# A change to a kernel

A Trainium2 kernel in raw Bass. Each change is traced through the code before it is run; then its result is given, and at the end why.

## The inputs

From the reference program:

~~~python
kernel_name = 'mk_vit_tower_d1_tok_img256_r4_30f2f9'
~~~

The reference program's inputs, by name, type and shape:

~~~text
x: float32 [4, 64, 64, 64]
L0_tok_qkv_w: float32 [192, 64]
L0_tok_qkv_b: float32 [192]
L0_tok_proj_w: float32 [64, 64]
L0_tok_proj_b: float32 [64]
L0_attn_W_dbc: float32 [64, 48]
L0_attn_W_dt: float32 [16, 64]
L0_attn_b_dt: float32 [64]
L0_attn_A_log: float32 [64, 16]
L0_attn_D: float32 [64]
L0_ffn_router_w: float32 [32, 64]
L0_ffn_router_b: float32 [32]
L0_ffn_W1: float32 [32, 64, 16]
L0_ffn_b1: float32 [32, 16]
L0_ffn_W2: float32 [32, 16, 64]
L0_ffn_b2: float32 [32, 64]
~~~

## The kernel

This version passes the check below. Parts that the changes do not touch are left out, as marked.

~~~python
from contextlib import ExitStack
import concourse.bass as bass
from concourse import mybir
F32 = mybir.dt.float32
I32 = mybir.dt.int32
BF16 = mybir.dt.bfloat16
ALU = mybir.AluOpType
ACT = mybir.ActivationFunctionType
AX = mybir.AxisListType
P = 128
C = 64
NH, HD = 8, 8
SIDE = 64
L = SIDE * SIDE
BATCH = 4
HALVES = 2
SLOTS = BATCH * L // P
# ... lines 18 to 20 left out
NS = 16
RANK = 16
NE, HID = 32, 16
# ... lines 24 to 27 left out
TAIL = 64
BLK = 504
BLOCKS = (L - TAIL) // BLK
# ... lines 31 to 42 left out
K_END = K_WIN + 2
def vit_layer(nc, x, qkv_w, qkv_b, proj_w, proj_b, w_dbc, w_dt, b_dt, a_log, d_skip,
              router_w, router_b, w1, b1, w2, b2, consts, out):
    ctx = ExitStack()
    with ctx:
        def sb(name, shape, dt=F32):
            return ctx.enter_context(nc.sbuf_tensor(name, shape, dt))
        def sem(name):
            return ctx.enter_context(nc.semaphore(name))
        psum = ctx.enter_context(nc.psum_tensor("psum", [P, 8, 512], F32))
        banks = [psum[:, i, :] for i in range(8)]
        kc = sb("kc", [P, K_END])
        h_all = sb("h_all", [P, SLOTS, C])
# ... lines 56 to 62 left out
        bias_col = sb("bias_col", [P, 1])
# ... lines 64 to 66 left out
        d_col = sb("d_col", [P, 1])
        a_neg = sb("a_neg", [P, NS])
# ... lines 69 to 74 left out
        moe = dict(w1x=sb("w1x", [P, NE, HID]), w2x=sb("w2x", [P, 4, C]), b1c=sb("b1c", [P, 4]),
                   b2p=sb("b2p", [96, C], BF16), b2r=sb("b2r", [96, C]), rw=sb("rw", [NE, 2, C]),
                   rwx=sb("rwx", [P, 2, NE]), rb_row=sb("rb_row", [P, NE]))
        with ExitStack() as stages:
            work = stages.enter_context(nc.sbuf_tensor("work", [P, 9168], F32))
# ... lines 80 to 141 left out
            with nc.Block() as block:
                @block.sync
                def _(sp):
                    sp.dma_start(kc[:, :], consts).then_inc(kc_in, 16)
# ... lines 146 to 156 left out
                    rw, rb_row, b1c, b2r, w1x, w2x = (moe[n] for n in ("rw", "rb_row", "b1c", "b2r", "w1x", "w2x"))
# ... lines 158 to 160 left out
                    sp.dma_start(rb_row[:, :], router_b.partition_broadcast(P)).then_inc(moe_in, 16)
# ... lines 162 to 166 left out
                    for d in range(2):
                        sp.dma_start(w1x[64 * d:64 * d + 64, :, :], w1.rearrange("e d h -> d e h")).then_inc(moe_in, 16)
                    sp.dma_start(w2x[:, :, :], w2.rearrange("(g e) h d -> (e h) g d", g=4)).then_inc(moe_in, 16)
# ... lines 170 to 177 left out
                def _(act):
# ... lines 179 to 187 left out
                    for n in range(0, 8, 2):
                        copy_x(act, act.activation, n, ACT.Copy).then_inc(x_even, 1)
                    act.wait_ge(bias_ready, 1)
                    for m in range(32):
                        dst, psum_in, bias, scale = copy_qk(act, m, m % 2)
                        act.activation(dst, psum_in, ACT.Identity, bias=bias, scale=scale).then_inc(qk_act, 1)
                        if m in TURN_AT:
                            copy_x(act, act.activation, TURN_AT[m], ACT.Copy).then_inc(x_even, 1)
                        if m == 20:
                            act.wait_ge(scan_in, 16 * 9)
                            act.activation(a_neg[:, :], a_neg[:, :], ACT.Exp).then_inc(a_done, 1)
# ... lines 199 to 202 left out
                def _(pool):
# ... lines 204 to 213 left out
                    for qk in range(2):
                        for eta in range(2):
# ... lines 216 to 222 left out
                            pool.tensor_tensor(dst[0], part(w_qkv_t), trig(K_COSR), ALU.mult).then_inc(rot_made, 1)
                            pool.tensor_tensor(dst[1], part(w_swap), trig(K_SINR), ALU.mult).then_inc(rot_made, 1)
# ... lines 225 to 233 left out
                            pool.sem_inc(rot_ready, 1)
# ... lines 235 to 247 left out
                def _(pe):
# ... lines 249 to 272 left out
                    pe.transpose(banks[2][:, P + C:2 * P], praw[:, :, :], kc[0:C, 0:C]).then_inc(wt_done, 1)
# ... lines 274 to 319 left out
                def _(dve):
# ... lines 321 to 339 left out
                    for qk in range(2):
                        rb_cos = psum[:, 1, 16 * qk + 16:16 * qk + 24]
                        dve.tensor_scalar(rb_cos, kc[:, K_COSC:K_COSC + 8], bqk[:, qk:qk + 1],
                                          SCALE if qk == 0 else 1.0, ALU.mult, ALU.mult).then_inc(prep, 1)
                    for qk in range(2):
                        rb_cos = psum[:, 1, 16 * qk + 16:16 * qk + 24]
                        dve.wait_ge(prep, 4 + qk)
                        dve.scalar_tensor_tensor(rbias[:, qk, :], kc[:, K_SINC:K_SINC + 8], bqk_swap[:, qk:qk + 1], rb_cos,
                                                 ALU.mult, ALU.add).then_inc(prep, 1)
                    dve.wait_ge(prep, 7)
                    dve.sem_inc(bias_ready, 1)
# ... lines 351 to 361 left out
                    for r in range(2):
                        q = slice(64 * r, 64 * r + 64)
                        dve.scalar_tensor_tensor(w_out[q, r, C:P], w_mean[q, :].broadcast_to([C, C]), 1.0 / C,
                                                 banks[2][q, 3 * C:4 * C], ALU.mult, ALU.add).then_inc(w_out_set, 1)
                    dve.wait_ge(bias_done, 1)
                    dve.tensor_copy(bias_col[:, :], banks[3][:, C:C + 1])
                    dve.tensor_reduce(nmean[:, :], banks[3][:, 0:C], AX.X, ALU.add, negate=True).then_inc(mean_done, 1)
                    dve.wait_ge(mean_done, 1)
                    dve.scalar_tensor_tensor(bias_c[:, :], nmean[:, :].broadcast_to([P, C]), 1.0 / C, banks[3][:, 0:C],
                                             ALU.mult, ALU.add).then_inc(mean_done, 1)
                    for m in range(32):
                        dst, psum_in, bias, scale = copy_qk(dve, m, 1 - m % 2)
                        dve.tensor_scalar(dst, psum_in, scale, bias, ALU.mult, ALU.add).then_inc(qk_dve, 1)
# ... lines 375 to 379 left out
                        if m == 24:
# ... lines 381 to 386 left out
                            dve.tensor_scalar(a_neg[:, :], a_neg[:, :], -1.0, None, ALU.mult).then_inc(a_done, 1)
# ... lines 388 to 408 left out
def mask_qk(pool, t, i):
    kc, raw = t["kc"], t["raw"]
# ... lines 411 to 417 left out
def attention(t, sem, take):
    kc, h_all, xT, qkT, u_all, banks, psum = (t[n] for n in ("kc", "h_all", "xT", "qkT", "u_all", "banks", "psum"))
# ... lines 420 to 451 left out
    def live(i, lag):
        return 0 <= i - lag < QUADS
    def first(i, lag=0):
        return i - lag <= 0
    def run_sp(sp, ahead):
        def body(i, par):
            if live(i, -1) and i >= 1:
                sp.wait_ge(k_masked, i)
                sp.wait_ge(q_masked, i)
                fetch_qk(sp, t, i + 1)
            if live(i, 0) and i >= 1:
                sp.wait_ge(v_done, i * 2)
                fetch_x(sp, t, i)
        steps(sp, body, ahead)
    def run_pool(pool, ahead):
        pool.memset(mhalf[:, :], -0.5).then_inc(power_set, 1)
        pool.wait_ge(power_set, 1)
        def body(i, par):
            if live(i, 3):
                pool.wait_ge(var_done, i - 2)
                pool.tensor_tensor(rstd[:, :], var[:, :], mhalf[:, :], ALU.pow).then_inc(rstd_done, 1)
                pool.wait_ge(rstd_done, i - 2)
                if not first(i, 3):
                    pool.wait_ge(u_turned, i - 3)
                pool.tensor_tensor(xh[:, :, :], xc[:, 1 - par, :, :],
                                   rstd[:, :].unsqueeze(2).broadcast_to([P, 4, C]), ALU.mult
                                   ).then_inc(xh_done, 1)
            if live(i, 2):
                pool.wait_ge(xc_done, i - 1)
                pool.tensor_tensor(xc[:, par, :, :], xc[:, par, :, :],
                                   bias_c[:, :].unsqueeze(1).broadcast_to([P, 4, C]), ALU.add).then_inc(xc_biased, 1)
                pool.wait_ge(xc_biased, i - 1)
                if not first(i, 2):
                    pool.wait_ge(ssum_done, i - 2)
                pool.tensor_tensor(sq[:, :, :], xc[:, par, :, :], xc[:, par, :, :], ALU.mult
                                   ).then_inc(sq_done, 1)
            if live(i, -2) and i >= -1:
                pool.wait_ge(qk_staged[par], (i + 2) // 2 * 128 + 128)
                pool.wait_ge(scores_done, i * 4 + 8)
                mask_qk(pool, t, i + 2)
        steps(pool, body, ahead)
    def run_pe(pe, ahead):
# ... lines 494 to 571 left out
        def body(i, par):
            if live(i, -1):
                scores(i + 1)
            if live(i, 4):
                turn_u(i - 4, i)
            if live(i, 0):
                turn(i, 1)
            if live(i, 1):
                turn_o(i - 1)
            if live(i, 0):
                products(i, par, 0)
                products(i, par, 1)
            if live(i, -1):
                values(i + 1)
            if live(i, 1):
                project(i - 1)
            if live(i, -1):
                turn(i + 1, 0)
        steps(pe, body, ahead)
    def run_act(act, ahead, amid):
        def exps(i, f):
            act.wait_ge(low_done, i * 2 + (f + 1))
            act.activation(prob[:, f], prob[:, f], ACT.Exp).then_inc(prob_done, 1)
        def copy_t(i, f):
            for half in range(2):
# ... lines 597 to 599 left out
                act.activation(prob_t[:, f, 4 * half:4 * half + 4, :].rearrange("p j q -> p (j q)"),
                               banks[4 + half][:, :], ACT.Copy).then_inc(prob_t_done, 1)
# ... lines 602 to 610 left out
        def copy_o(i):
# ... lines 612 to 614 left out
            act.activation(o_t[:, :], banks[7][:, 0:2 * P], ACT.Copy).then_inc(o_copied, 1)
        projected = banks[7].rearrange("p (s o d) -> p s o d", s=4, o=2)
        act.wait_ge(ones_set, 2)
        def body(i, par):
            if live(i, 4):
                act.wait_ge(u_turned, i - 3)
                j = i - 4
                at = ORDER[j] // 2 * 512 + ORDER[j] % 2 * 32
                act.activation(raster(u_all, at), banks[6][:, 0:256].rearrange(
                    "p (k r x) -> p k r x", k=2, r=8), ACT.Copy).then_inc(u_copied, 1)
            if live(i, 0):
                copy_t(i, 1)
            if live(i, 1):
                copy_o(i - 1)
            amid(i)
            if live(i, -1):
                exps(i + 1, 0)
                copy_v(i + 1, 1 - par)
                exps(i + 1, 1)
                copy_t(i + 1, 0)
            if live(i, 1):
                act.wait_ge(proj_done, i)
                if not first(i, 2):
                    act.wait_ge(xh_done, i - 2)
                act.activation(xc[:, 1 - par, :, :], projected[:, :, 1, :], ACT.Copy).then_inc(xc_done, 1)
                act.activation(h_all[:, bass.ds(ORDER[i - 1] * 4, 4), :], projected[:, :, 0, :], ACT.Copy
                               ).then_inc(h_done, 1)
        steps(act, body, ahead)
    def run_dve(dve, ahead):
# ... lines 644 to 662 left out
        def body(i, par):
            if live(i, -1):
                lower(i + 1, 0)
                lower(i + 1, 1)
            if live(i, 0):
                normalise(i)
            if live(i, 2):
                dve.wait_ge(sq_done, i - 1)
                dve.tensor_reduce(ssum[:, :], sq[:, :, :], AX.X, ALU.add).then_inc(ssum_done, 1)
                dve.wait_ge(ssum_done, i - 1)
                dve.tensor_scalar(var[:, :], ssum[:, :], 1.0 / C, LN_EPS, ALU.mult, ALU.add
                                  ).then_inc(var_done, 1)
# ... lines 675 to 677 left out
def raster(arr, at):
    a = arr[:, bass.ds(at, 7 * SIDE + 32)]
    return bass.AP(tensor=a.tensor, offset=a.offset, ap=[list(a.ap[0]), [16, 2], [SIDE, 8], [1, 16]],
                   dep_tracking_offset=a.dep_tracking_offset)
def carve(work, start=0):
# ... lines 683 to 694 left out
def both_stages(nc, block, ctx, t, work):
    w1x, w2x, b1c, b2p, b2r, rwx, rb_row, rw = (
        t[n] for n in ("w1x", "w2x", "b1c", "b2p", "b2r", "rwx", "rb_row", "rw"))
    kc, psum, u, y, du, later, w_delta, wd, b_col, d_col, bias_col, a_neg = (
        t[n] for n in ("kc", "psum", "u", "y", "du", "later", "w_delta", "wd", "b_col", "d_col", "bias_col", "a_neg"))
    ident = kc[:, K_IDENT:K_IDENT + P]
    def sb(name, shape, dt=F32):
        return ctx.enter_context(nc.sbuf_tensor(name, shape, dt))
    def sem(name):
        return ctx.enter_context(nc.semaphore(name))
# ... lines 705 to 708 left out
    STEP = 1024
    CH = HALVES * L // STEP
# ... lines 711 to 713 left out
    eps = sb("eps", [P, 1])
    alive = sb("alive", [P, 2 * NS])
    alive_n = sb("alive_n", [1, 2 * NS + 1], I32)
    a_n = sb("a_n", [P, 1])
    RING = 3
# ... lines 719 to 725 stand in the diff
    CHUNK = ((0, 3), (0, 2), (0, 1), (1, 3), (1, 2), (0, 0), (1, 1), (1, 0))
    Z_BANK = (0, 2, 0, 5, 2, 0, 5, 2)
    WIDE_BANK = (7, 5, 6, 7, 5, 6, 7, 5)
    wide = flat[:, 0:2 * NS * P].rearrange("p (n a t) -> p n a t", a=2, t=TAIL)
# ... lines 730 to 733 left out
    u_tail, later_tail, du_tail, y_tail = (
        buf[:, :].rearrange("p (a t) -> p a t", a=2)[:, :, L - TAIL:L] for buf in (u, later, du, y))
    def chunk(k):
        return CHUNK[k][0] * L + CHUNK[k][1] * STEP
# ... lines 738 to 751 left out
    delta_done, suffix_done, du_pool = sem("delta_done"), sem("suffix_done"), sem("du_pool")
    rmin_done, alive_done, count_done, flag_done = sem("rmin_done"), sem("alive_done"), sem("count_done"), sem("flag_done")
    wide_set, tail_bc = sem("wide_set"), sem("tail_bc")
    tail_cum, tail_ln, tail_rec = sem("tail_cum"), sem("tail_ln"), sem("tail_rec")
    tail_du, tail_term, tail_sum, tail_gain = sem("tail_du"), sem("tail_term"), sem("tail_sum"), sem("tail_gain")
    tail_prod, tail_acc, tail_y, y_tail_set = sem("tail_prod"), sem("tail_acc"), sem("tail_y"), sem("y_tail_set")
    y_set, w_zeroed, w_made, rep_staged = sem("y_set"), sem("w_zeroed"), sem("w_made"), sem("rep_staged")
    b_done, c_done, cum_done, lnc_done, rec_done = (
# ... lines 760 to 765 stand in the diff
        eng.wait_ge(flag_done, 2)
        def load(n):
            return eng.value_load(alive_n[0:1, n:n + 1], min_val=0, max_val=P)
        return [(load(n), load(n + NS)) for n in range(SLOW)], load(2 * NS)
    def skip(eng, mine, have, n):
        if not (isinstance(have, int) and have == 0):
            eng.wait_ge(mine[-1], have)
        for s in mine:
            eng.sem_inc(s, n)
    def rest(eng, mine, some, start, full, near, none=lambda states: None):
        with eng.If(some > 0):
            with eng.Fori(SLOW, NS) as n:
# ... lines 778 to 780 left out
                with eng.If(is_far > 0):
                    full(n)
                with eng.Else():
                    with eng.If(is_near > 0):
                        skip(eng, mine, n * BLOCKS, BLOCKS - 1)
# ... lines 786 to 798 left out
    def _(pe):
        def z(k):
            pe.wait_ge(u_copied, QUADS if CHUNK[k][0] else QUADS // 2)
            if k in (2, 4, 5, 6, 7):
                pe.wait_ge(delta_done, {2: 1, 4: 2, 5: 3, 6: 4, 7: 5}[k])
# ... lines 804 to 807 left out
        def spread(p):
            if 3 <= p < 7:
                pe.wait_ge(tail_term, p - 2)
            if p == 7:
                pe.wait_ge(tail_gain, 1)
            pe.matmul(psum[:, WIDE_BANK[p], :], same[:, :], flat[:, p * PIECE:p * PIECE + PIECE],
                      start=True, stop=True).then_inc(tail_bc, 1)
# ... lines 815 to 826 left out
        pe.transpose(psum[:, 7, 0:NE], rw[:, :, :], kc[0:NE, 0:NE]).then_inc(rw_turned, 1)
# ... lines 828 to 838 left out
        pe.wait_ge(delta_done, 7)
        for p in range(1, 3):
            spread(p)
        alive_of, some = flags(pe)
        for p in range(3, 8):
            spread(p)
        def body(q, blk, wb, wc):
            if not (isinstance(q, int) and q == 0):
                pe.wait_ge(term_done, q)
            else:
                pe.wait_ge(delta_done, CH)
                pe.wait_ge(w_made, 8)
            for k, w, done in ((0, wb, b_done), (2, wc, c_done)):
                if k == 2 and not (isinstance(q, int) and q == 0):
                    pe.wait_ge(out_done, q)
                for half in range(HALVES):
                    m = pe.matmul(psum[:, k + half, 0:BLK], w[:, :],
                                  u[:, half * L + blk * BLK:half * L + blk * BLK + BLK], start=True, stop=True)
                m.then_inc(done, 1)
# ... lines 858 to 862 left out
        mine = (b_done, c_done)
# ... lines 864 to 891 left out
    def _(act):
        def below(k):
            act.wait_ge(z_done, k + 1)
            b = Z_BANK[k]
            act.activation(tmp(k), psum[:, b:b + 2, :].rearrange("p b n -> p (b n)"), ACT.Relu,
                           bias=knee_b[:, 0:1], scale=-1.0).then_inc(below_done, 1)
        def grown(k):
            act.wait_ge(below_done, k + 1)
            act.activation(tmp(k), tmp(k), ACT.Exp, scale=-1.0, bias=knee[:, 0:1]).then_inc(e_done, 1)
        def logged(k):
            act.wait_ge(e_done, k + 1)
            act.activation(tmp(k), tmp(k), ACT.Ln, bias=1.0).then_inc(ln_done, 1)
# ... lines 904 to 929 left out
        for m in range(2):
            k = slice(m * 1024, m * 1024 + 1024)
            act.wait_ge(tail_arg, m + 1)
            act.activation(tail_a[:, k], tail_a[:, k], ACT.Exp).then_inc(tail_cum, 1)
            act.wait_ge(tail_cum, m + 1)
            act.activation(tail_b[:, k], tail_a[:, k], ACT.Ln, bias=eps[:, 0:1]).then_inc(tail_ln, 1)
        for k in range(7, CH):
# ... lines 937 to 940 left out
        act.activation(tail_b[:, :], tail_b[:, :], ACT.Exp, scale=-1.0).then_inc(tail_rec, 1)
        def exponent(q, blk, r, scale):
            if isinstance(q, int) and q == 0:
                act.wait_ge(suffix_done, CH)
                act.wait_ge(tail_bc, 2)
            if isinstance(q, int) and q == 1:
                act.wait_ge(tail_bc, 6)
            if not (isinstance(q, int) and q < RING):
                act.wait_ge(ratio_done, q - (RING - 1))
                act.wait_ge(sum_done, q - (RING - 2))
            act.activation(cums[r], block_of(later, blk), ACT.Exp, scale=scale).then_inc(cum_done, 1)
        def logarithm(q, r):
            act.wait_ge(cum_done, q + 1)
            if isinstance(q, int) and q == 0:
# ... lines 955 to 969 stand in the diff
            for k in range(BLOCKS):
                if k < BLOCKS - 1:
                    exponent(q + (k + 1), k + 1, (r + k + 1) % RING, scale)
# ... lines 973 to 1004 stand in the diff
                skip(act, mine, BLOCKS + 1, BLOCKS - 1)
            with act.Else():
                skip(act, mine, BLOCKS, BLOCKS)
# ... lines 1008 to 1014 stand in the diff
    @block.gpsimd
    def _(pool):
        pool.memset(ones[:, :], 1.0).then_inc(const_set, 1)
        pool.memset(eps[:, :], SCAN_EPS).then_inc(const_set, 1)
# ... lines 1019 to 1031 left out
        pool.tensor_copy(b2p[:, :], b2r[:, :]).then_inc(b2_split, 1)
        pool.wait_ge(b2_split, 1)
        done = 1
        for j in range(1, 3):
            for k in range(j, 3):
                q = slice(32 * k, 32 * k + 32)
                pool.tensor_tensor(b2r[q, :], b2r[q, :], b2p[q, :], ALU.subtract).then_inc(b2_split, 1)
                done += 1
                pool.wait_ge(b2_split, done)
                pool.tensor_copy(b2p[q, :], b2r[q, :]).then_inc(b2_split, 1)
# ... lines 1042 to 1048 left out
        pool.memset(later[:, L - 1:L], 0.0).then_inc(last_set, 1)
        pool.memset(later[:, 2 * L - 1:2 * L], 0.0).then_inc(last_set, 1)
# ... lines 1051 to 1055 left out
        def tail_argument(m):
# ... lines 1057 to 1059 left out
            pool.tensor_tensor(tail_a[:, m * 1024:m * 1024 + 1024].rearrange("p (n a t) -> p n a t", a=2, t=TAIL),
                               a_neg[:, m * 8:m * 8 + 8].unsqueeze(2).unsqueeze(3).broadcast_to(wide_t),
                               later_tail.unsqueeze(1).broadcast_to(wide_t), ALU.mult).then_inc(tail_arg, 1)
        def times_u(k):
            pool.wait_ge(suffix_done, k + 1)
            pool.tensor_tensor(du[:, part(k)], du[:, part(k)], u[:, part(k)], ALU.mult).then_inc(du_pool, 1)
        def tail_times(j):
            pool.wait_ge(tail_ln, j // 2 + 1)
            pool.wait_ge(du_pool, 4)
            pool.tensor_tensor(tail_a[:, piece(j)].rearrange("p (n a t) -> p n a t", a=2, t=TAIL),
                               tail_a[:, piece(j)].rearrange("p (n a t) -> p n a t", a=2, t=TAIL),
                               du_tail.unsqueeze(1).broadcast_to([P, 4, 2, TAIL]), ALU.mult).then_inc(tail_du, 1)
# ... lines 1072 to 1082 left out
        mine = (duc_done, y_added)
        alive_of, some = flags(pool)
        times_u(6)
        times_u(7)
        def duc(q, blk, r):
            pool.wait_ge(lnc_done, q + 1)
            pool.wait_ge(du_pool, CH)
# ... lines 1090 to 1099 stand in the diff
            pool.tensor_tensor(tail_a[:, piece(j)], tail_a[:, piece(j)], tail_b[:, piece(j)], ALU.mult
# ... lines 1101 to 1122 stand in the diff
            for k in range(BLOCKS - 1):
                duc(BLOCKS + k + 1, k + 1, (BLOCKS + k + 1) % RING)
                add(BLOCKS + k, k)
            add(2 * BLOCKS - 1, BLOCKS - 1)
        with pool.Else():
            with pool.If(alive_of[1][1] > 0):
                duc(BLOCKS, BLOCKS - 1, BLOCKS % RING)
                kept_back()
                add(BLOCKS, BLOCKS - 1)
                pool.wait_ge(duc_done, BLOCKS + 1)
# ... lines 1133 to 1138 stand in the diff
                pool.wait_ge(s, n * BLOCKS)
            pool.wait_ge(tail_y, n * 2 + 1)
            pool.tensor_copy(a_n[:, :], a_neg[:, bass.ds(n, 1)]).then_inc(rep_staged, 1)
            pool.wait_ge(rep_staged, n * 5 + 1)
# ... lines 1143 to 1148 left out
        def full(n):
            for k in range(BLOCKS):
                duc(n * BLOCKS + k, k, k % RING)
                add(n * BLOCKS + k, k)
        def near(n):
            duc(n * BLOCKS + (BLOCKS - 1), BLOCKS - 1, (BLOCKS - 1) % RING)
            add(n * BLOCKS + (BLOCKS - 1), BLOCKS - 1)
        pool.sem_inc(rep_staged, SLOW * 5)
        rest(pool, mine, some, start, full, near)
    @block.vector
    def _(dve):
        dve.memset(knee[:, :], KNEE).then_inc(knee_set, 1)
        dve.memset(rwx[:, :, :], 0.0).then_inc(rwx_zeroed, 1)
        dve.tensor_scalar(knee_b[:, :], b_col[:, :], -1.0, KNEE, ALU.mult, ALU.add).then_inc(knee_set, 1)
        def delta(k):
# ... lines 1164 to 1167 left out
            dve.scalar_tensor_tensor(du[:, part(k)], psum[:, b:b + 2, :].rearrange("p b n -> p (b n)"), b_col[:, 0:1],
                                     tmp(k), ALU.add, ALU.max).then_inc(delta_done, 1)
        def suffix(k):
            dve.wait_ge(delta_done, k + 1)
# ... lines 1172 to 1174 left out
            first = 0.0
            if CHUNK[k][1] < 3:
                dve.wait_ge(suffix_done, ahead_of(k) + 1)
                first = later[:, chunk(k) + STEP - 1:chunk(k) + STEP]
            dve.tensor_tensor_scan(backwards(later, at - 1, n), unit.to_broadcast([P, n]), backwards(du, at, n),
                                   first, ALU.mult, ALU.add).then_inc(suffix_done, 1)
        def tail_times_b(j):
            dve.wait_ge(tail_bc, j + 1)
# ... lines 1183 to 1191 left out
        def tail_times_c(j):
            dve.wait_ge(tail_bc, j + 5)
            dve.wait_ge(tail_rec, 1)
            dve.tensor_tensor(tail_b[:, piece(j)], tail_b[:, piece(j)], psum[:, WIDE_BANK[j + 4], :], ALU.mult
                              ).then_inc(tail_gain, 1)
# ... lines 1197 to 1208 left out
        dve.memset(segments.rearrange("p (r t) -> p r t", t=TAIL)[:, :, 0], 0.0).then_inc(seg_set, 1)
        for k in range(1, 3):
            delta(k)
            suffix(k)
        dve.tensor_tensor(wide[:, :, 0], u_tail[:, 0].unsqueeze(1).broadcast_to([P, 2 * NS, TAIL]),
# ... lines 1214 to 1220 stand in the diff
            dve.tensor_scalar(low[:, m:m + 1], later[:, last:last + 1], later[:, L + last:L + last + 1], None,
                              ALU.min).then_inc(rmin_done, 1)
        dve.wait_ge(rmin_done, 2)
        dve.tensor_tensor(decay, a_neg[:, :].unsqueeze(1).broadcast_to([P, 2, NS]),
                          low.unsqueeze(2).broadcast_to([P, 2, NS]), ALU.mult).then_inc(rmin_done, 1)
# ... lines 1226 to 1232 left out
        for b in range(2):
            q = slice(64 * b, 64 * b + 64)
            dve.tensor_copy(rwx[q, b, :], psum[q, 7, 0:NE]).then_inc(rw_read, 1)
# ... lines 1236 to 1248 left out
        suffix(7)
        tail_times_b(2)
        tail_times_b(3)
        for j in range(4):
# ... lines 1253 to 1259 stand in the diff
            dve.tensor_tensor(a, a, psum[:, 0:2, 0:BLK], ALU.mult).then_inc(term_done, 1)
            dve.wait_ge(term_done, q + 1)
            for half in range(HALVES):
                first = 0.0 if fresh else cums[(r - 1) % RING][:, half, BLK - 1:BLK]
# ... lines 1264 to 1311 stand in the diff
            dve.wait_ge(rep_staged, n * 5 + 5)
        def full(n):
            whole(n * BLOCKS)
            carry(n, (BLOCKS - 1) % RING)
        def near(n):
            body(n * BLOCKS + (BLOCKS - 1), (BLOCKS - 1) % RING, True)
            carry(n, (BLOCKS - 1) % RING)
        rest(dve, mine, some, start, full, near, lambda states: dve.sem_inc(tail_y, 2 * states))
        dve.wait_ge(tail_acc, 1)
        dve.wait_ge(tail_y, 2 * NS + 1)
        dve.tensor_copy(y_tail, carried).then_inc(y_tail_set, 1)
        dve.wait_ge(y_tail_set, 1)
        dve.tensor_tensor(y_tail, y_tail, psum[:, 7, 0:P].rearrange("p (a t) -> p a t", a=2), ALU.add
# ... lines 1325 to 1328 left out
def store_quad(eng, out, src, i, done, parts=(0, 1, 2, 3)):
    at = i // 2 * 512 + i % 2 * 32 + i // 16 * L
    flat = out.rearrange("b t d -> (b t) d")
    for n in parts:
        k, b2 = n // 2, n % 2
        a = flat[bass.ds(at + (k * 16 + b2 * L), 1), :]
        dst = bass.AP(tensor=a.tensor, offset=a.offset, ap=[[SIDE * C, 8], [C, 16], [1, C]],
# ... lines 1336 to 1343 stand in the diff
    def sem(name):
        return ctx.enter_context(nc.semaphore(name))
# ... lines 1346 to 1351 stand in the diff
    sq = sb("m_sq", [P, 4, C])
    ssum = sb("m_ssum", [P, 4])
    var = sb("m_var", [P, 4])
# ... lines 1355 to 1362 left out
    mark = sb("mark", [P, 4, 3, NE], BF16)
    mark_t = sb("mark_t", [96, 2, 2 * P], BF16)
    hid = sb("hid", [P, 4, 4 * P])
# ... lines 1366 to 1371 stand in the diff
    x_turned, x_copied, logits_done, lg_done = sem("m_x_turned"), sem("m_x_copied"), sem("logits_done"), sem("lg_done")
    best_done, eq_done, rank_done, chosen = sem("best_done"), sem("eq_done"), sem("rank_done"), sem("chosen")
    mark_turned, mark_act, mark_dve = sem("mark_turned"), sem("mark_act"), sem("mark_dve")
# ... lines 1375 to 1382 left out
    def steps(eng, body):
        for i in range(-2, LAST + 1):
            body(i)
    def live(i, lag):
        return not isinstance(i, int) or 0 <= i - lag < QUADS
    def first(i, lag=0):
        return isinstance(i, int) and i - lag <= 0
    with nc.Block() as block:
# ... lines 1391 to 1394 left out
                store_quad(sp, out, out_st[:, i % 2], i, stored[i % 2], (0, 1) if i == QUADS - 1 else (0, 1, 2, 3))
            for par in range(2):
                sp.wait_ge(stored[par], QUADS // 2 * 64)
# ... lines 1398 to 1408 stand in the diff
                pool.tensor_tensor(sq[:, :, :], xc[:, :, :], xc[:, :, :], ALU.mult).then_inc(sq_done, 1)
                pool.wait_ge(var_done, i + 1)
                pool.tensor_tensor(rstd[:, :], var[:, :], mhalf[:, :], ALU.pow).then_inc(rstd_done, 1)
                pool.wait_ge(rstd_done, i + 1)
                if not first(i):
                    pool.wait_ge(x_turned, i)
                pool.tensor_tensor(xh[:, :, :], xc[:, :, :], rstd[:, :].unsqueeze(2).broadcast_to([P, 4, C]),
                                   ALU.mult).then_inc(xh_done, 1)
            steps(pool, body)
        @block.tensor
        def _(pe):
# ... lines 1420 to 1424 left out
            def x_part(i, g, b, start):
                q = slice(64 * b, 64 * b + 64)
                for c in range(2):
                    m = pe.matmul(psum[64 * c:64 * c + 64, HID_BANK[g], 256 * b:256 * b + 256],
                                  w1x[q, g * 8 + 4 * c:g * 8 + 4 * c + 4, :],
# ... lines 1430 to 1432 left out
            def body(i):
# ... lines 1434 to 1468 left out
                if live(i, -1):
                    pe.wait_ge(y_staged, i + 2)
# ... lines 1471 to 1476 left out
                    m.then_inc(y_turned, 1)
# ... lines 1478 to 1484 left out
                if live(i, 1):
                    pe.wait_ge(x_copied, i)
                    for k in range(2):
                        m = pe.matmul(psum[:, 1, 256 + k * 2 * NE:256 + k * 2 * NE + 2 * NE], x_t[:, (i - 1) % 2, k, :],
                                      rwx[:, :, :], start=True, stop=True, skip_group_check=True)
                    m.then_inc(logits_done, 1)
                if live(i, 2):
                    for b in range(2):
                        pe.matmul(psum[64 * b:64 * b + 64, 6, 0:256], b2p[:, :], mark_t[:, b, :],
                                  start=True, stop=False, skip_group_check=True)
                    for g in OUT_ORDER:
# ... lines 1496 to 1499 left out
                        for b in range(2):
                            m = pe.matmul(psum[64 * b:64 * b + 64, 6, 0:256], w2x[:, g, :],
# ... lines 1502 to 1505 left out
            steps(pe, body)
        @block.scalar
        def _(act):
            def relu(i, g):
# ... lines 1510 to 1518 stand in the diff
                    act.activation(mark_t[:, 0, :], psum[0:96, 2, 0:256], ACT.Copy).then_inc(mark_act, 1)
                if live(i, 1):
                    act.wait_ge(x_turned, i)
                    act.activation(x_t[:, (i - 1) % 2, :, :].rearrange("p k t -> p (k t)"), psum[:, 1, 0:256], ACT.Copy
                                   ).then_inc(x_copied, 1)
                if live(i, 2):
                    if not first(i, 2):
                        act.wait_ge(o_done, i * 2 - 4)
                    relu(i, 0)
                    relu(i, 1)
# ... lines 1529 to 1536 stand in the diff
                        act.wait_ge(o_turned, i - 2)
                    act.activation(o_t[:, :, :].rearrange("p k t -> p (k t)"), psum[:, 6, 0:256], ACT.Copy
                                   ).then_inc(o_copied, 1)
            steps(act, body)
# ... lines 1541 to 1543 left out
        def _(dve):
            def body(i):
# ... lines 1546 to 1548 left out
                if live(i, 3):
                    dve.wait_ge(o_turned, i - 2)
                    if not first(i, 4):
                        dve.wait_ge(stored[(i - 3) % 2], (i - 3) // 2 * 64)
                    dve.scalar_tensor_tensor(out_st[:, (i - 3) % 2], psum[:, 0, 256:512].rearrange("p (s d) -> p s d", s=4),
                                             0.0, h_all[:, bass.ds(i * 4 - 12, 4), :], ALU.max, ALU.add
# ... lines 1555 to 1561 left out
                if live(i, -1):
                    h = h_all[:, bass.ds(i * 4 + 4, 4), :]
                    dve.wait_ge(y_turned, i + 2)
# ... lines 1565 to 1568 left out
                    dve.tensor_reduce(nsum[:, :], h, AX.X, ALU.add, negate=True).then_inc(nsum_done, 1)
# ... lines 1570 to 1572 left out
                    dve.scalar_tensor_tensor(xc[:, :, :], nsum[:, :].unsqueeze(2).broadcast_to([P, 4, C]),
                                             1.0 / C, h, ALU.mult, ALU.add).then_inc(xc_done, 1)
                if live(i, 1):
                    dve.wait_ge(logits_done, i)
                    dve.tensor_tensor(lg[:, :, :], psum[:, 1, 256:256 + 4 * NE].rearrange("p (s e) -> p s e", s=4),
                                      rb_row[:, :].unsqueeze(1).broadcast_to([P, 4, NE]), ALU.add).then_inc(lg_done, 1)
# ... lines 1579 to 1595 left out
                if live(i, -1):
                    dve.wait_ge(sq_done, i + 2)
                    dve.tensor_reduce(ssum[:, :], sq[:, :, :], AX.X, ALU.add).then_inc(ssum_done, 1)
# ... lines 1599 to 1645 left out
~~~

## The check

Each version is built for the chip and then run in the instruction-level simulator with its race detector on. The run must end, and the outputs must be finite and agree with the reference within bounds. A version can fail by a data race, a semaphore race, a deadlock, NaN or inf, wrong values, a read of memory that it has not written, or a refusal by the build. The simulator fills memory that was never written with NaN and refuses most reads of bytes that still belong to an earlier tile.

## Change 1, to the kernel above

~~~diff
--- before.py
+++ after.py
@@ -719,7 +719,8 @@
     bufs = take([P, RING + 2, 2 * BLK])
     flat = bufs[:, :, :].rearrange("p a n -> p (a n)")
     cums = [bufs[:, r, :].rearrange("p (a t) -> p a t", a=2) for r in (0, 2, 4)]
-    log_cum, ratio = (bufs[:, r, :].rearrange("p (a t) -> p a t", a=2) for r in (1, 3))
+    odd_buf, even_buf = (bufs[:, r, :].rearrange("p (a t) -> p a t", a=2) for r in (1, 3))
+    ratio, log_bank = odd_buf, psum[:, 5:7, 0:BLK]
     carried = psum[:, 4, P:2 * P].rearrange("p (a t) -> p a t", a=2)
     segments = psum[:, 4, 2 * P:4 * P]
     knee, knee_b = sb("knee", [P, 1]), sb("knee_b", [P, 1])
@@ -760,6 +761,10 @@
         sem("b_done"), sem("c_done"), sem("cum_done"), sem("lnc_done"), sem("rec_done"))
     duc_done, term_done, sum_done, ratio_done, out_done, y_added = (
         sem("duc_done"), sem("term_done"), sem("sum_done"), sem("ratio_done"), sem("out_done"), sem("y_added"))
+    def log_of(q):
+        return odd_buf if isinstance(q, int) and q == 0 else log_bank
+    def rec_of(q):
+        return odd_buf if isinstance(q, int) and q < BLOCKS and q % 2 else even_buf
     def block_of(arr, blk):
         return arr[:, :].rearrange("p (a t) -> p a t", a=2)[:, :, blk * BLK:blk * BLK + BLK]
     def flags(eng):
@@ -955,15 +960,18 @@
                 act.wait_ge(tail_bc, 4)
             else:
                 act.wait_ge(rec_done, q)
-            act.activation(log_cum, cums[r], ACT.Ln, bias=eps[:, 0:1]).then_inc(lnc_done, 1)
+                act.wait_ge(tail_gain, 4)
+            act.activation(log_of(q), cums[r], ACT.Ln, bias=eps[:, 0:1]).then_inc(lnc_done, 1)
         def recip(q):
             act.wait_ge(lnc_done, q + 1)
-            if isinstance(q, int) and q == 0:
-                act.wait_ge(tail_gain, 4)
+            if isinstance(q, int) and q < 2:
+                act.wait_ge(tail_bc, 8)
+            elif isinstance(q, int) and q <= BLOCKS:
+                act.wait_ge(ratio_done, q - 1)
             else:
                 act.wait_ge(ratio_done, q)
-            act.activation(psum[:, 5:7, 0:BLK], log_cum, ACT.Exp, scale=-1.0).then_inc(rec_done, 1)
-        def whole(q, scale, after):
+            act.activation(rec_of(q), log_of(q), ACT.Exp, scale=-1.0).then_inc(rec_done, 1)
+        def whole(q, scale):
             r = q if isinstance(q, int) else 0
             exponent(q, 0, r % RING, scale)
             logarithm(q, r % RING)
@@ -973,32 +981,25 @@
                 recip(q + k)
                 if k < BLOCKS - 1:
                     logarithm(q + (k + 1), (r + k + 1) % RING)
-                after(k)
         def last_block(q, r, scale):
             exponent(q, BLOCKS - 1, r, scale)
             logarithm(q, r)
             recip(q)
-        def nothing(k):
-            pass
-        def skipped(k):
-            act.activation(block_of(y, k), block_of(u, k), ACT.Identity, bias=bias_col[:, 0:1], scale=d_col[:, 0:1]).then_inc(y_set, 1)
         mine = (cum_done, lnc_done, rec_done)
         alive_of, some = flags(act)
         with act.If(alive_of[0][0] > 0):
-            whole(0, a_neg[:, 0:1], skipped)
+            whole(0, a_neg[:, 0:1])
         with act.Else():
             act.wait_ge(suffix_done, CH)
             act.wait_ge(tail_bc, 8)
             act.wait_ge(tail_gain, 4)
-            for k in range(BLOCKS):
-                skipped(k)
             with act.If(alive_of[0][1] > 0):
                 skip(act, mine, 0, BLOCKS - 1)
                 last_block(BLOCKS - 1, (BLOCKS - 1) % RING, a_neg[:, 0:1])
             with act.Else():
                 skip(act, mine, 0, BLOCKS)
         with act.If(alive_of[1][0] > 0):
-            whole(BLOCKS, a_neg[:, 1:2], nothing)
+            whole(BLOCKS, a_neg[:, 1:2])
         with act.Else():
             with act.If(alive_of[1][1] > 0):
                 last_block(BLOCKS, BLOCKS % RING, a_neg[:, 1:2])
@@ -1008,7 +1009,7 @@
         def start(n):
             act.wait_ge(rep_staged, n * 5 + 1)
         def full(n):
-            whole(n * BLOCKS, a_n[:, 0:1], nothing)
+            whole(n * BLOCKS, a_n[:, 0:1])
         def near(n):
             last_block(n * BLOCKS + (BLOCKS - 1), (BLOCKS - 1) % RING, a_n[:, 0:1])
         rest(act, mine, some, start, full, near)
@@ -1090,10 +1091,12 @@
             pool.tensor_tensor(cums[r], cums[r], block_of(du, blk), ALU.mult).then_inc(duc_done, 1)
         def add(q, blk):
             pool.wait_ge(out_done, q + 1)
-            pool.wait_ge(y_set, min(q + 1, BLOCKS) if isinstance(q, int) else BLOCKS)
-            if not (isinstance(q, int) and q < BLOCKS):
-                pool.wait_ge(y_added, q)
+            pool.wait_ge(y_added, q)
             pool.tensor_tensor(block_of(y, blk), block_of(y, blk), ratio, ALU.add).then_inc(y_added, 1)
+        def times_rec(blk):
+            pool.wait_ge(sum_done, blk + 1)
+            pool.wait_ge(rec_done, blk + 1)
+            pool.tensor_tensor(block_of(y, blk), cums[blk % RING], rec_of(blk), ALU.mult).then_inc(ratio_done, 1)
         def tail_product(j):
             pool.wait_ge(tail_sum, j + 1)
             pool.wait_ge(tail_gain, j + 1)
@@ -1101,22 +1104,30 @@
                                ).then_inc(tail_prod, 1)
         with pool.If(alive_of[0][0] > 0):
             duc(0, 0, 0)
+            duc(1, 1, 1)
+            tail_product(0)
             for k in range(BLOCKS - 1):
-                duc(k + 1, k + 1, (k + 1) % RING)
-                add(k, k)
-                if 1 <= k < 5:
+                times_rec(k)
+                if k < BLOCKS - 2:
+                    duc(k + 2, k + 2, (k + 2) % RING)
+                if 2 <= k < 5:
                     tail_product(k - 1)
         with pool.Else():
             for j in range(4):
                 tail_product(j)
+            pool.wait_ge(delta_done, CH)
+            pool.memset(y[:, :].rearrange("p (a t) -> p a t", a=2)[:, :, 0:L - TAIL], 0.0).then_inc(y_set, 1)
+            pool.wait_ge(y_set, 1)
             with pool.If(alive_of[0][1] > 0):
-                skip(pool, mine, 0, BLOCKS - 1)
+                pool.sem_inc(duc_done, BLOCKS - 1)
                 duc(BLOCKS - 1, BLOCKS - 1, (BLOCKS - 1) % RING)
             with pool.Else():
-                skip(pool, mine, 0, BLOCKS)
+                pool.sem_inc(duc_done, BLOCKS)
         def kept_back():
             with pool.If(alive_of[0][1] > 0):
-                add(BLOCKS - 1, BLOCKS - 1)
+                times_rec(BLOCKS - 1)
+                pool.wait_ge(ratio_done, BLOCKS)
+            pool.sem_inc(y_added, BLOCKS)
         with pool.If(alive_of[1][0] > 0):
             duc(BLOCKS, 0, BLOCKS % RING)
             kept_back()
@@ -1133,6 +1144,7 @@
                 skip(pool, mine, BLOCKS + 1, BLOCKS - 1)
             with pool.Else():
                 kept_back()
+                pool.wait_ge(out_done, BLOCKS)
                 skip(pool, mine, BLOCKS, BLOCKS)
         def start(n):
             for s in (c_done, rec_done, out_done, y_added):
@@ -1214,7 +1226,7 @@
                           wd[:, RANK:].unsqueeze(2).broadcast_to([P, 2 * NS, TAIL]), ALU.mult).then_inc(wide_set, 1)
         delta(3)
         suffix(3)
-        dve.tensor_scalar(carried, u_tail, d_col[:, 0:1], bias_col[:, 0:1], ALU.mult, ALU.add).then_inc(tail_y, 1)
+        dve.memset(carried, 0.0).then_inc(tail_y, 1)
         low, decay = psum[:, 4, 8:10], psum[:, 4, 16:16 + 2 * NS].rearrange("p (m n) -> p m n", m=2)
         dve.wait_ge(suffix_done, 4)
         for m, last in enumerate((L - TAIL - BLK - 1, L - TAIL - 1)):
@@ -1253,7 +1265,7 @@
             tail_times_c(j)
         for j in range(1, 4):
             tail_run(j)
-        def body(q, r, fresh):
+        def add_up(q, r, fresh):
             a = cums[r]
             dve.wait_ge(b_done, q + 1)
             dve.wait_ge(duc_done, q + 1)
@@ -1264,48 +1276,73 @@
                 m = dve.tensor_tensor_scan(a[:, half, :], unit.to_broadcast([P, BLK]), a[:, half, :],
                                            first, ALU.mult, ALU.add)
             m.then_inc(sum_done, 1)
+        def times_c(blk):
+            dve.wait_ge(ratio_done, blk + 1)
+            dve.wait_ge(c_done, blk + 1)
+            dve.tensor_tensor(block_of(y, blk), block_of(y, blk), psum[:, 2:4, 0:BLK], ALU.mult).then_inc(out_done, 1)
+        def finish(q, r):
             dve.wait_ge(sum_done, q + 1)
             dve.wait_ge(rec_done, q + 1)
-            if not (isinstance(q, int) and q < 1):
+            if isinstance(q, int) and q == BLOCKS:
+                dve.wait_ge(ratio_done, q)
+            else:
                 dve.wait_ge(y_added, q)
-            dve.tensor_tensor(ratio, a, psum[:, 5:7, 0:BLK], ALU.mult).then_inc(ratio_done, 1)
+            dve.tensor_tensor(ratio, cums[r], rec_of(q), ALU.mult).then_inc(ratio_done, 1)
             dve.wait_ge(ratio_done, q + 1)
             dve.wait_ge(c_done, q + 1)
             dve.tensor_tensor(ratio, ratio, psum[:, 2:4, 0:BLK], ALU.mult).then_inc(out_done, 1)
+        def body(q, r, fresh):
+            add_up(q, r, fresh)
+            finish(q, r)
         def whole(q):
             r = q if isinstance(q, int) else 0
             for k in range(BLOCKS):
                 body(q + k, (r + k) % RING, k == 0)
-        def carry(n, r):
+        def carry(n, r, have=0):
             dve.wait_ge(tail_y, n * 2 + 1)
+            if isinstance(n, int):
+                dve.wait_ge(sum_done, have)
             for half in range(HALVES):
                 g = tail_b[:, n * P + half * TAIL:n * P + half * TAIL + TAIL] if isinstance(n, int) else (
                     tail_b[:, bass.ds(n * P + half * TAIL, TAIL)])
                 dve.scalar_tensor_tensor(carried[:, half, :], g, cums[r][:, half, BLK - 1:BLK], carried[:, half, :],
                                          ALU.mult, ALU.add).then_inc(tail_y, 1)
+        def kept_back():
+            with dve.If(alive_of[0][1] > 0):
+                times_c(BLOCKS - 1)
         mine = (term_done, sum_done, ratio_done, out_done)
         alive_of, some = flags(dve)
         dve.wait_ge(tail_gain, 4)
         with dve.If(alive_of[0][0] > 0):
-            whole(0)
-            carry(0, (BLOCKS - 1) % RING)
+            add_up(0, 0, True)
+            for k in range(1, BLOCKS):
+                add_up(k, k % RING, False)
+                times_c(k - 1)
+            carry(0, (BLOCKS - 1) % RING, BLOCKS)
         with dve.Else():
             with dve.If(alive_of[0][1] > 0):
                 skip(dve, mine, 0, BLOCKS - 1)
-                body(BLOCKS - 1, (BLOCKS - 1) % RING, True)
-                carry(0, (BLOCKS - 1) % RING)
+                add_up(BLOCKS - 1, (BLOCKS - 1) % RING, True)
+                carry(0, (BLOCKS - 1) % RING, BLOCKS)
             with dve.Else():
                 skip(dve, mine, 0, BLOCKS)
                 dve.sem_inc(tail_y, 2)
         with dve.If(alive_of[1][0] > 0):
-            whole(BLOCKS)
-            carry(1, (2 * BLOCKS - 1) % RING)
+            add_up(BLOCKS, BLOCKS % RING, True)
+            kept_back()
+            finish(BLOCKS, BLOCKS % RING)
+            for k in range(1, BLOCKS):
+                body(BLOCKS + k, (BLOCKS + k) % RING, False)
+            carry(1, (2 * BLOCKS - 1) % RING, 2 * BLOCKS)
         with dve.Else():
             with dve.If(alive_of[1][1] > 0):
-                body(BLOCKS, BLOCKS % RING, True)
-                carry(1, BLOCKS % RING)
+                add_up(BLOCKS, BLOCKS % RING, True)
+                carry(1, BLOCKS % RING, BLOCKS + 1)
+                kept_back()
+                finish(BLOCKS, BLOCKS % RING)
                 skip(dve, mine, BLOCKS + 1, BLOCKS - 1)
             with dve.Else():
+                kept_back()
                 skip(dve, mine, BLOCKS, BLOCKS)
                 dve.sem_inc(tail_y, 2)
         def start(n):
@@ -1336,8 +1373,8 @@
                       dep_tracking_offset=a.dep_tracking_offset)
         eng.dma_start(dst, src[:, 2 * k + b2, :]).then_inc(done, 16)
 def experts(nc, ctx, t, out):
-    kc, psum, y, h_all, w1x, w2x, b1c, b2p, rwx, rb_row = (
-        t[n] for n in ("kc", "psum", "y", "h_all", "w1x", "w2x", "b1c", "b2p", "rwx", "rb_row"))
+    kc, psum, u, y, d_col, bias_col, h_all, w1x, w2x, b1c, b2p, rwx, rb_row = (
+        t[n] for n in ("kc", "psum", "u", "y", "d_col", "bias_col", "h_all", "w1x", "w2x", "b1c", "b2p", "rwx", "rb_row"))
     ident = kc[:, K_IDENT:K_IDENT + P]
     def sb(name, shape, dt=F32):
         return ctx.enter_context(nc.sbuf_tensor(name, shape, dt))
@@ -1346,6 +1383,7 @@
     off = sb("off", [P, NE, HID], BF16)
     ident_b = sb("ident_b", [P, P], BF16)
     y_st = sb("y_st", [P, 2, P])
+    skip_st = sb("skip_st", [P, 2, P])
     h_seen = sb("h_seen", [P, 1])
     nsum = sb("m_nsum", [P, 4])
     xc = sb("m_xc", [P, 4, C])
@@ -1366,6 +1404,7 @@
     o_t = sb("m_o_t", [P, 2, P])
     out_st = sb("out_st", [P, 2, 4, C])
     power_set, masks_set = sem("m_power_set"), sem("masks_set")
+    skip_made = sem("skip_made")
     y_staged, y_turned, h_done = sem("y_staged"), sem("y_turned"), sem("m_h_done")
     nsum_done, xc_done, sq_done, ssum_done = sem("m_nsum_done"), sem("m_xc_done"), sem("m_sq_done"), sem("m_ssum_done")
     var_done, rstd_done, xh_done = sem("m_var_done"), sem("m_rstd_done"), sem("m_xh_done")
@@ -1398,11 +1437,21 @@
         @block.gpsimd
         def _(pool):
             pool.memset(mhalf[:, :], -0.5).then_inc(power_set, 1)
+            def stage_y(i):
+                pool.wait_ge(skip_made, i + 1)
+                if not first(i):
+                    pool.wait_ge(y_turned, i)
+                pool.tensor_tensor(y_st[:, :, :].rearrange("p k (r x) -> p k r x", r=8),
+                                   skip_st[:, :, :].rearrange("p k (r x) -> p k r x", r=8),
+                                   raster(y, i // 2 * 512 + i % 2 * 32), ALU.add).then_inc(y_staged, 1)
+            stage_y(0)
             pool.tensor_copy(ident_b[:, :], ident).then_inc(masks_set, 1)
             pool.tensor_scalar(off[:, :, :], kc[:, K_EYE:K_EYE + NE].unsqueeze(2).to_broadcast([P, NE, HID]),
                                1.0, BIG, ALU.subtract, ALU.mult).then_inc(masks_set, 1)
             pool.wait_ge(power_set, 1)
             def body(i):
+                if live(i, -1) and i >= 0:
+                    stage_y(i + 1)
                 if not live(i, 0):
                     return
                 pool.wait_ge(xc_done, i + 1)
@@ -1510,9 +1559,10 @@
                 act.wait_ge(hid_done, i * 4 + (g - 7))
                 act.activation(hid[:, g, :], psum[:, HID_BANK[g], :], ACT.Relu, bias=b1c[:, g:g + 1]
                                ).then_inc(relu_act, 1)
-            def stage_y(i):
-                act.activation(y_st[:, :, :].rearrange("p k (r x) -> p k r x", r=8),
-                               raster(y, i // 2 * 512 + i % 2 * 32), ACT.Copy).then_inc(y_staged, 1)
+            def stage_skip(i):
+                act.activation(skip_st[:, :, :].rearrange("p k (r x) -> p k r x", r=8),
+                               raster(u, i // 2 * 512 + i % 2 * 32), ACT.Identity, bias=bias_col[:, 0:1],
+                               scale=d_col[:, 0:1]).then_inc(skip_made, 1)
             def body(i):
                 if live(i, 2):
                     act.wait_ge(mark_turned, i * 2 - 3)
@@ -1529,8 +1579,8 @@
                     relu(i, 3)
                 if live(i, -2):
                     if i >= -1:
-                        act.wait_ge(y_turned, i + 2)
-                    stage_y(i + 2)
+                        act.wait_ge(y_staged, i + 2)
+                    stage_skip(i + 2)
                 if live(i, 2):
                     act.wait_ge(o_done, i * 2 - 2)
                     if not first(i, 2):
~~~

### Trace

1. The diff, hunk by hunk.
 - Buffers: the slots of bufs 1 and 3 become odd_buf and even_buf; ratio moves to slot 1; log_bank is PSUM banks 5-6.
 - log_of and rec_of choose the buffers.
 - ACT: logarithm and recip get new waits; skipped and its y_set increments go.
 - Pool: times_rec writes y and increments ratio_done; the dead branch clears y; kept_back changes, and one out_done wait is added.
 - DVE: carried starts at 0; body splits into add_up and finish; times_c multiplies y by C; carry gets a sum_done wait.
 - experts: u, d_col and bias_col come in; skip_st and skip_made are new; stage_y moves to Pool and stage_skip is on ACT.

2. Sizes. BLOCKS = (4096-64)/504 = 8. A slot of bufs is 1008 floats, and wide uses floats 0..4095 in eight pieces of 512. Slot 1 (1008..2015) meets pieces 1-3, and ln(0) waits `tail_bc, 4`. Slot 3 (3024..4031) meets pieces 5-7, and recip(0) waits `tail_bc, 8`. Slot 4 (cums[2], from 4032) meets piece 7; exponent(2) has no wait of its own but follows recip(0) on ACT, behind that wait. All three slots are free when written.

3. Banks 5-6. Is ACT's Ln there safe against PE and DVE? WIDE_BANK uses 5 and 6 for pieces 1, 2, 4, 5, 7; the last readers are tail_times_c(1) and (3). logarithm for q>=1 waits `tail_gain, 4`. The DVE reads of `psum[:, 5:7, 0:BLK]` are gone, so ACT alone uses these banks then. The PSUM page of the Trainium skill counts any two engines on one bank and quadrant as a collision; none is left in the printed lines. ACT may read and write fp32 PSUM.

4. Reciprocal buffers, first state. ln(0) fills odd_buf and recip(0) reads it into even_buf. ln(1) waits `rec_done, q` = 1, and recip(1) waits lnc_done 2 before writing odd_buf, so log 0 has been consumed. recip(2) reuses even_buf after ratio_done 1, times_rec(0). recip(7) reuses odd_buf after ratio_done 6, times_rec(5). recip(8) writes even_buf after ratio_done 7, times_rec(6). finish(8) writes ratio, the same bytes as odd_buf, after `ratio_done, q` = 8, which is times_rec(7). recip(9) waits ratio_done 9. No reuse is early.

5. Ring of cums. exponent(3) overwrites slot 0 after ratio_done 1 and sum_done 2, so times_rec(0) and the scan that took its last column are done. exponent(10) overwrites cums[1], which carry(0) reads. It waits sum_done 9, a scan after carry(0) on DVE, whose queue the Trainium skill's PSUM page calls strict FIFO. carry(0) itself reads add_up(7)'s result after `sum_done, have` = 8, which replaces the wait that finish held.

6. Does the new order wait on itself? Pool runs duc(0), duc(1), tail_product(0), times_rec(0), duc(2). duc(1) needs ln(1), which needs recip(0), tail_gain 4 and nothing from Pool in this branch. ACT's exponent(3) needs ratio 1 and sum 2; add_up(1) needs duc_done 2, already issued. Middle trip k=3: Pool's times_rec(3) needs sum 4 and rec 4; duc(5) needs ln(5), so recip(4), with ratio 3. Last trip k=6 has no duc. PE's C matmul q waits out_done q, produced by times_c(q-1) after add_up(q), which from PE needs only b_done q+1, already incremented by the B matmul. At q=8, kept_back supplies out_done 8 after add_up(8). No cycle.

7. tail_product(0) moves earlier. Products 1-3 stay at k=2,3,4; they formerly followed add(k), which needed out_done k+1, and now follow times_rec(k) and duc(k+2), which need sum k+1 and ln k+3. No later B matmul is needed. PE's consumer of tail_prod is left out.

8. Counts in the branches. First state near only: DVE's skip adds 7 to ratio_done, then add_up(7) gives sum 8, and Pool's times_rec(7) gives ratio 8 after that sum, so the two increments are ordered. Both dead: DVE skips 8. kept_back stands in all three Pool branches and adds 8 to y_added; add(8) waits 8. Nobody printed waits for a value between 1 and 7. Second state dead: DVE's times_c(7) comes first, Pool waits `out_done, BLOCKS`, and each skips 8. The totals agree.

9. Is y complete and ordered? Live: times_rec writes blocks 0-6, kept_back block 7; the far test uses a suffix sum taken 504 columns before the near one, so a live far block implies a live near one. Dead: the memset covers columns 0..4031 of each half, after delta_done 8 in case y is scratch earlier, and y_set 1 is awaited. The tail is written by `tensor_copy(y_tail, carried)`. add(8) waits out_done 9, which follows times_c(7), so DVE's writes to y precede Pool's additions. No printed wait on y_set remains except Pool's own.

10. Legality. times_rec on Pool takes cums, odd_buf or even_buf, and y, all SBUF. times_c has one PSUM input. finish has none. DVE's memset of carried is fp32 PSUM.

11. Values. carried drops d*u+bias, and skipped drops it for the blocks; stage_skip adds `u*d_col+bias_col` for every raster position, the tail included, exactly once. u is never written in both_stages in the printed lines. Where u is allocated is left out, so its lifetime into experts cannot be read; skip_st is only 1 KiB per partition.

12. Staging handshake. stage_skip(n) for n>=1 waits y_staged n, so stage_y(n-1) has read skip_st. stage_y(n) waits skip_made n+1 and y_turned n, so PE has read y_st. Quads: stage_y(0) up front, then 1..31 from body(0..30); stage_skip runs 0..31 from body(-2..29).

13. Could Pool's stage_y hold up sq? DVE body(j) waits sq_done j+2, from Pool body(j+1), which first needs skip_made j+3, from ACT body(j) after relu(j,0), (1), (3). Those need hidden matmuls of quad j-2. The cycle would close only if these needed something DVE does after its sq_done wait in body(j). relu 2 is not on ACT, and its place on DVE and the HID_BANK values are left out. Banks 0, 1, 2 and 6 have other printed uses, which leaves four for hidden groups, so group 3 need not await group 2. Nothing printed closes a cycle.

14. Weighing. No race, overwritten operand or miscount was found in the scan. The riskiest new access is finish(8) writing ratio over odd_buf, closed by `dve.wait_ge(ratio_done, q)` at q = 8. What remains open is the handshake of step 13 and u's lifetime, both resting on unprinted lines. The forecast is a pass.

Verdict before the run: it passes the check (chance of passing: 79 in 100).

### Result

The version passed the check. It also gave the right result on a Trainium2 chip.

## Why change 1 passed

A near version failed with a data race:

~~~text
RaceCondition: Single-core race (core 0)
READ(work) without proper synchronization with prior op WRITE(work) which is DVE instruction #407, but this READ is only synchronized with DVE instructions through #406.
Prior Instruction I-7935 : DVE TensorScalarPtr wait:S[term_done]>=8 out=[dt.float32@work_set+2016:[[9168, 128], [1, 504]]] in=[dt.float32@psum_set+2048:[[4096, 128], [0, 504]], dt.float32@work_set+503:[[9168, 128], [1, 1]], dt.float32@work_set+2016:[[9168, 128], [1, 504]]] op0=AluOpType.mult reverse0=False op1=AluOpType.add reverse1=False apply_transpose=False is_tensor_scalar_addr=False is_scalar_tensor_tensor=True is_tensor_tensor_scan=True negate_second_output=False 
[cut]
~~~

From that version to this one:

~~~diff
--- before.py
+++ after.py
@@ -1299,6 +1299,8 @@
             for k in range(BLOCKS):
                 body(q + k, (r + k) % RING, k == 0)
-        def carry(n, r):
+        def carry(n, r, have=0):
             dve.wait_ge(tail_y, n * 2 + 1)
+            if isinstance(n, int):
+                dve.wait_ge(sum_done, have)
             for half in range(HALVES):
                 g = tail_b[:, n * P + half * TAIL:n * P + half * TAIL + TAIL] if isinstance(n, int) else (
@@ -1317,10 +1319,10 @@
                 add_up(k, k % RING, False)
                 times_c(k - 1)
-            carry(0, (BLOCKS - 1) % RING)
+            carry(0, (BLOCKS - 1) % RING, BLOCKS)
         with dve.Else():
             with dve.If(alive_of[0][1] > 0):
                 skip(dve, mine, 0, BLOCKS - 1)
                 add_up(BLOCKS - 1, (BLOCKS - 1) % RING, True)
-                carry(0, (BLOCKS - 1) % RING)
+                carry(0, (BLOCKS - 1) % RING, BLOCKS)
             with dve.Else():
                 skip(dve, mine, 0, BLOCKS)
@@ -1332,9 +1334,9 @@
             for k in range(1, BLOCKS):
                 body(BLOCKS + k, (BLOCKS + k) % RING, False)
-            carry(1, (2 * BLOCKS - 1) % RING)
+            carry(1, (2 * BLOCKS - 1) % RING, 2 * BLOCKS)
         with dve.Else():
             with dve.If(alive_of[1][1] > 0):
                 add_up(BLOCKS, BLOCKS % RING, True)
-                carry(1, BLOCKS % RING)
+                carry(1, BLOCKS % RING, BLOCKS + 1)
                 kept_back()
                 finish(BLOCKS, BLOCKS % RING)
~~~

The easiest place to break is `carry`. It reads `cums[r][:, half, BLK - 1:BLK]`, the last column that the scan in `add_up` writes. The old `body` waited `dve.wait_ge(sum_done, q + 1)` before `carry` ran. That wait now stands in `finish`, which the first state never calls. `times_c(6)` waits only for ratio_done 7 and c_done 7, and `tail_y` does not cover the scan. `dve.wait_ge(sum_done, have)` restores the order with have = 8.

The near version lacked it. Its message names the prior write: a scan behind `S[term_done]>=8`, so q = 7, into `work_set+2016`, with its initial value at `work_set+503`. With slots of 1008 floats these are cums[1] and column 503 of cums[0], the half 0 scan of `add_up(7, 1, False)`. The reader is cut off, but the repair adds waits only in `carry`, so it is the half 0 read in `carry(0, ...)`.

The message's rule is that a DVE read needs synchronization even with an earlier DVE write. The Trainium skill's VectorE page agrees: the DRAIN does not make a same-engine read-after-write safe. It also reports that one intervening DVE op removed the stale read on trn2, so whether the near version does harm on a chip is not shown.

The trace in hindsight. The forecast was right. Step 5 decided it: "after `sum_done, have` = 8, which replaces the wait that finish held" is the line the near version lacked. Step 14 ranked `finish(8)` over odd_buf as the riskiest access; that place holds too, through `dve.wait_ge(ratio_done, q)` at 8.

One sentence is false. Step 10 says of PSUM inputs that "finish has none", but its second multiply reads `psum[:, 2:4, 0:BLK]`. That is one PSUM input, which the Vector engine may take, so the verdict does not change. Slots against pieces, the ratio_done counts of recip(2), recip(7) and recip(8), the 8 added to y_added in all three Pool branches, and the 32 staged quads all recount.

Step 13 rested on left-out lines (`HID_BANK`, relu 2), and step 11 left u's lifetime open. The pass settles both for the simulator, and the right result on the chip agrees.

To carry over. When a DVE routine is split and a wait moves into one part, check every later same-engine read of that result on paths that skip that part: each still needs a wait that covers the producer, or an explicit drain.
